# A change to a kernel

A Trainium2 kernel in Tile. Each change is traced through the code before it is run; then its result is given, and at the end why.

## The inputs

From the reference program:

~~~python
kernel_name = 'mk_conv_seq_d1_conv_nchw512_3e84c6'
def setup_inputs(seed: int = 0):
    np.random.seed(seed)
    _w = jnp.asarray
    def _rec_inputs():
        import jax
        import jax.numpy as jnp
        _gk = jax.random.key(seed)
        x = -0.0001732 + 1 * jax.random.normal(jax.random.fold_in(_gk, 1), (4, 512, 48, 48), jnp.float32)
        return x
    x = _rec_inputs()
    def _L0_conv_setup():
        import math
        import jax, jax.numpy as jnp
        import numpy as np
        EPS = 1e-05
        NUM_GROUPS = 32
        def _group_norm(x, scale, bias):
            b, c, h, w = x.shape
            xr = x.reshape(b, NUM_GROUPS, c // NUM_GROUPS, h, w)
            mean = xr.mean(axis=(2, 3, 4), keepdims=True)
            var = xr.var(axis=(2, 3, 4), keepdims=True)
            xn = ((xr - mean) * jax.lax.rsqrt(var + EPS)).reshape(b, c, h, w)
            return xn * scale[None, :, None, None] + bias[None, :, None, None]
        key = jax.random.key(seed)
        ks = jax.random.split(key, 4)
        B, C, H, W = (4, 512, 48, 48)
        return {'x': jax.random.normal(ks[0], (B, C, H, W), dtype=jnp.float32), 'gn_scale': jnp.ones((C,), dtype=jnp.float32), 'gn_bias': jnp.zeros((C,), dtype=jnp.float32), 'qkv_w': jax.random.normal(ks[1], (3 * C, C), dtype=jnp.float32) * (1.0 / math.sqrt(C)), 'qkv_b': jnp.zeros((3 * C,), dtype=jnp.float32), 'proj_w': jax.random.normal(ks[2], (C, C), dtype=jnp.float32) * (1.0 / math.sqrt(C)), 'proj_b': jnp.zeros((C,), dtype=jnp.float32), 'num_heads': 8}
    _L0_conv_all = _L0_conv_setup()
    _L0_conv_in = {k: v for k, v in _L0_conv_all.items() if k in ('gn_scale', 'gn_bias', 'qkv_w', 'qkv_b', 'proj_w', 'proj_b', )}
    del _L0_conv_all
    return {
        "x": x,
        "L0_conv_gn_scale": _L0_conv_in["gn_scale"],
        "L0_conv_gn_bias": _L0_conv_in["gn_bias"],
        "L0_conv_qkv_w": _L0_conv_in["qkv_w"],
        "L0_conv_qkv_b": _L0_conv_in["qkv_b"],
        "L0_conv_proj_w": _L0_conv_in["proj_w"],
        "L0_conv_proj_b": _L0_conv_in["proj_b"],
    }
~~~

## The kernel

This version passes the check below. Parts that the changes do not touch are left out, as marked.

~~~python
import math
from collections import deque
from contextlib import ExitStack
import numpy as np
import concourse.bass as bass
import concourse.tile as tile
from concourse import mybir
from concourse._compat import with_exitstack
from concourse.masks import make_identity
F32 = mybir.dt.float32
F32R = mybir.dt.float32r
F16 = mybir.dt.float16
I32 = mybir.dt.int32
AF = mybir.ActivationFunctionType
ALU = mybir.AluOpType
AX = mybir.AxisListType
PSUM = bass.MemoryType.PSUM
DRAM = bass.MemoryType.DRAM
B, C, T = 4, 512, 48 * 48
HEADS, D = 8, 64
GROUP = C // 32
EPS = 1e-5
P = 128
NC = C // P
NPAIR = HEADS // 2
NG = B * NPAIR
NT = T // P
SCALE = float(np.float16(1.0 / math.sqrt(math.sqrt(D))))
BURST = 3
BEHIND = 2
LAG = 2
GTB = 384
GNB = T // GTB
GTPB = GTB // P
QB = 512
QBLOCKS = [(o, min(QB, T - o)) for o in range(0, T, QB)]
NQ = len(QBLOCKS)
SUM_MIN, SUM_MAX = 256.0, 60000.0
IDLE = {"sync": 62, "scalar": 27, "gpsimd": 64, "tensor": 190}
# ... lines 40 to 51 left out
):
    nc = tc.nc
    const = ctx.enter_context(tc.tile_pool(name="const", bufs=1))
    xpool = ctx.enter_context(tc.tile_pool(name="xpool", bufs=2))
    blkp = ctx.enter_context(tc.tile_pool(name="blkp", bufs=2))
    apool = ctx.enter_context(tc.tile_pool(name="apool", bufs=5))
    ppool = ctx.enter_context(tc.tile_pool(name="ppool", bufs=4))
    work = ctx.enter_context(tc.tile_pool(name="work", bufs=2))
    ps_s = ctx.enter_context(tc.tile_pool(name="ps_s", bufs=2, space=PSUM))
    ps_av = ctx.enter_context(tc.tile_pool(name="ps_av", bufs=1, space=PSUM))
    ps_m = ctx.enter_context(tc.tile_pool(name="ps_m", bufs=2, space=PSUM))
    ps_w = ctx.enter_context(tc.tile_pool(name="ps_w", bufs=1, space=PSUM))
    def load_x(b):
        chunks = []
        for c in range(NC):
            t = xpool.tile([P, T], F32, tag=f"x{c}", name=f"x_{b}_{c}")
            for h in range(2):
                cols = bass.ts(h, T // 2)
                nc.sync.dma_start(t[:, cols], x[b, bass.ts(c, P), cols])
            chunks.append(t)
        return chunks
    xs = {0: load_x(0)}
    gsc = const.tile([P, NC], F32, name="gsc")
    gbi = const.tile([P, NC], F32, name="gbi")
    bqkv = const.tile([P, 3 * NC], F32, name="bqkv")
    bproj = const.tile([P, NC], F32, name="bproj")
    wqkv = const.tile([P, NC, 3 * C], F32, name="wqkv")
    wproj = const.tile([P, NC, C], F32, name="wproj")
# ... lines 80 to 83 left out
    for part in (1, 0, 2):
# ... lines 85 to 89 left out
    ident = const.tile([P, P], F16, name="ident")
    make_identity(nc, ident)
    gmat = const.tile([P, P // GROUP, GROUP], F32, name="gmat")
# ... lines 93 to 104 left out
    mhalf = const.tile([P, NC], F32, name="mhalf")
    nc.gpsimd.memset(mhalf, -0.5)
    bqk = const.tile([P, 2 * NC], F32, name="bqk")
    nc.vector.tensor_scalar(bqk, bqkv[:, : 2 * NC], SCALE, None, ALU.mult)
    kq = []
    for s in range(2):
        ke = const.tile([P, T], F16, name=f"ke{s}")
        ko = const.tile([P, T], F16, name=f"ko{s}")
        qe = const.tile([P, T], F16, name=f"qe{s}")
        qo = const.tile([P, T], F16, name=f"qo{s}")
        vv = const.tile([P, NT, 2, D + 1], F16, name=f"vv{s}")
# ... lines 116 to 121 left out
    sums = []
    for s in range(2):
        t = const.tile([P, GTB], F32, name=f"sums{s}")
# ... lines 125 to 127 left out
    def norm_items(b):
        mv = work.tile([P, NC, 2], F32, tag="mv", name=f"mv_{b}")
        items = []
        def chunk(c):
            st = work.tile([P, GNB, 6], F32, tag="st", name=f"st_{b}_{c}")
            for j in range(GNB):
                nc.vector.bn_stats(st[:, j, :], xs[b][c][:, bass.ts(j, GTB)])
            nc.vector.bn_aggr(mv[:, c, :], st.rearrange("p j s -> p (j s)"))
        def finish():
            pm = ps_w.tile([P, NC], F32, tag="pw", name=f"gmean_{b}")
            nc.tensor.matmul(pm, gmat2, mv[:, :, 0], start=True, stop=True)
            mean = work.tile([P, NC], F32, tag="gmean", name=f"mean_{b}")
            nc.vector.tensor_copy(mean, pm)
            dev = work.tile([P, NC], F32, tag="gdev", name=f"dev_{b}")
            nc.vector.tensor_tensor(dev, mv[:, :, 0], mean, ALU.subtract)
            dev2 = work.tile([P, NC], F32, tag="gdev2", name=f"dev2_{b}")
            nc.vector.tensor_tensor(dev2, dev, dev, ALU.mult)
            var = work.tile([P, NC], F32, tag="gvar", name=f"var_{b}")
            nc.vector.tensor_tensor(var, mv[:, :, 1], dev2, ALU.add)
            pv = ps_w.tile([P, NC], F32, tag="pw", name=f"gvar_{b}")
            nc.tensor.matmul(pv, gmat2, var, start=True, stop=True)
            veps = work.tile([P, NC], F32, tag="veps", name=f"veps_{b}")
            nc.vector.tensor_scalar(veps, pv, EPS, None, ALU.add)
            rstd = work.tile([P, NC], F32, tag="rstd", name=f"rstd_{b}")
            nc.gpsimd.tensor_tensor(rstd, veps, mhalf, ALU.pow)
            ga = work.tile([P, NC], F32, tag="ga", name=f"ga_{b}")
            nc.vector.tensor_tensor(ga, rstd, gsc, ALU.mult)
            mga = work.tile([P, NC], F32, tag="mga", name=f"mga_{b}")
            nc.vector.tensor_tensor(mga, mean, ga, ALU.mult)
            gb = work.tile([P, NC], F32, tag="gb", name=f"gb_{b}")
# ... lines 158 to 163 left out
    def pair_items(g):
        b, pr = divmod(g, NPAIR)
        ke, ko, qe, qo, vv = kq[g % 2]
        hn, pw = {}, {}
        items = []
        def load_hn(key, j):
            t = blkp.tile([P, NC, GTB], F32, tag="blk", name=f"hn_{g}_{key}")
# ... lines 171 to 181 left out
        def mm(part, key, c, name):
            if c == 0:
                pw[name] = ps_w.tile([P, GTB], F32, tag="pw", name=f"{name}_{g}")
            o = part * C + pr * P
            nc.tensor.matmul(
                pw[name],
                wqkv[:, c, o : o + P],
                hn[key][:, c, :],
                start=(c == 0),
                stop=(c == NC - 1),
            )
        def project(part, key, name, done):
            for c in range(NC):
                def one(c=c):
                    mm(part, key, c, name)
                    if c == NC - 1:
                        done(pw[name])
                items.append((0.64, one))
        def put_qk(part, j, even, odd):
            def done(ps):
                col = part * NPAIR + pr
                for lo, t in ((0, even), (D, odd)):
                    nc.scalar.activation(
                        t[lo : lo + D, bass.ts(j, GTB)],
                        ps[lo : lo + D, :],
                        AF.Identity,
                        bias=bqk[lo : lo + D, col : col + 1],
                        scale=SCALE,
                    )
            return done
        def put_v(j):
            def done(ps):
                vt = work.tile([P, GTB], F16, tag="vt", name=f"vt_{g}_{j}")
                col = 2 * NPAIR + pr
                nc.scalar.activation(vt, ps, AF.Identity, bias=bqkv[:, col : col + 1])
                pt = ps_w.tile([P, GTPB, 2, D], F16, tag="pw", name=f"vtr_{g}_{j}")
                for i in range(GTPB):
                    nc.tensor.transpose(
                        pt[:, i, :, :].rearrange("p h d -> p (h d)"),
                        vt[:, bass.ts(i, P)],
                        ident,
                    )
                nc.vector.tensor_copy(vv[:, bass.ts(j, GTPB), :, 0:D], pt)
            return done
        def max_tile(j, i, s, mx):
            t0 = (j * GTPB + i) * P
            for h, (q, k) in enumerate(((qe, ke), (qo, ko))):
                lo = h * D
                pm = ps_m.tile([P, GTB], F32, tag="pm", name=f"pm_{g}_{j}_{i}_{s}_{h}")
# ... lines 231 to 238 left out
        def put_max(j, mx):
            nm = work.tile([P, 2, GTPB], F32, tag="nm", name=f"nm_{g}_{j}")
            nc.vector.tensor_reduce(nm, mx, AX.X, ALU.max, negate=True)
            hl = work.tile([P, 2, GTPB, 2], F16, tag="hl", name=f"hl_{g}_{j}")
            nc.vector.tensor_copy(hl[:, :, :, 0], nm)
            nc.vector.tensor_tensor(hl[:, :, :, 1], nm, hl[:, :, :, 0], ALU.subtract)
            pt = ps_w.tile([P, GTB], F32, tag="pw", name=f"mt_{g}_{j}")
# ... lines 246 to 258 left out
        for j in range(GNB):
# ... lines 260 to 263 left out
            def new_mx(j=j, mx=mx):
                mx[0] = work.tile([P, 2, GTPB, GNB], F32, tag="mx", name=f"mx_{g}_{j}")
# ... lines 266 to 275 left out
    def proj_items(b, j):
        cols = bass.ts(j, GTB)
        at, pw = {}, {}
        def load():
            at[0] = blkp.tile([P, NC, GTB], F32, tag="blk", name=f"a32_{b}_{j}")
            for c in range(NC):
                nc.gpsimd.tensor_copy(at[0][:, c, :], atts[b * NPAIR + c][:, cols])
        def one(o, c):
            if c == 0:
                pw[o] = ps_w.tile([P, GTB], F32, tag="pw", name=f"pr_{b}_{j}_{o}")
# ... lines 286 to 303 left out
    def attend(g, items):
        ke, ko, qe, qo, vv = kq[g % 2]
        heads = ((ke, qe, D + 2), (ko, qo, P))
        att = apool.tile([P, T], F16, tag="att", name=f"att_{g}")
# ... lines 308 to 310 left out
        done, nxt = 0.0, 0
        pt, av, avs = {}, {}, {}
        def scores(k):
            j, h, s = steps[k]
            kk, qq, rows = heads[h]
            ps = ps_s.tile([P, 2, 512], F32, tag="ps", name=f"ps_{g}_{k}")
            for i in range(2):
                nc.tensor.matmul(
                    ps[:, i, :GTB],
                    kk[0:rows, bass.ts(2 * s + i, P)],
                    qq[0:rows, bass.ts(j, GTB)],
                    start=True,
                    stop=True,
                )
            pt[k] = ppool.tile([P, 2, GTB], F16, tag="p", name=f"p_{g}_{k}")
            nc.scalar.activation(pt[k], ps[:, :, :GTB], AF.Exp)
        def values(k):
            j, h, s = steps[k]
            if s == 0:
                av[0] = ps_av.tile([D + 1, GTB], F32, tag="av", name=f"av_{g}_{j}_{h}")
            for i in range(2):
                nc.tensor.matmul(
                    av[0],
                    vv[:, 2 * s + i, h, :],
                    pt[k][:, i, :],
                    start=(s == 0 and i == 0),
                    stop=(s == NT // 2 - 1 and i == 1),
                )
            del pt[k]
            if s < NT // 2 - 1:
                return
            if h == 0:
                avs[j] = work.tile([P, GTB], F32, tag="avs", bufs=3, name=f"avs_{g}_{j}")
            sm = sums[(j // 2) % 2]
            r = 32 * (2 * (j % 2) + h)
            nc.vector.tensor_copy(avs[j][h * D : (h + 1) * D, :], av[0][0:D, :])
            nc.scalar.copy(sm[r : r + 1, :], av[0][D : D + 1, :])
            if h == 0 or j % 2 == 0:
                return
            inv = work.tile([P, GTB], F32, tag="inv", name=f"inv_{g}_{j}")
            nc.vector.reciprocal(inv[0:97, :], sm[0:97, :])
            for jj in (j - 1, j):
                r = 64 * (jj % 2)
                ib = work.tile([P, GTB], F32, tag="ib", name=f"ib_{g}_{jj}")
# ... lines 355 to 358 left out
                )
        n = len(steps)
        for k in range(n + LAG):
            if k < n:
                scores(k)
            share = total * (k + 1) / (n - 4)
            while nxt < len(items) and done <= share:
                w, run = items[nxt]
                run()
                done += w
                nxt += 1
            if k >= LAG:
                values(k - LAG)
        while nxt < len(items):
            items[nxt][1]()
            nxt += 1
    def merged(items, at_block):
        found = []
        for it in items:
            if it[0] == "block":
                found += at_block(it[1])
            else:
                found.append(it)
        return found
    nothing = lambda j: []
    for _, run in norm_items(0) + merged(pair_items(0), nothing):
        run()
    last = B * NPAIR - 1
    for g in range(last + 1):
        b, pr = divmod(g, NPAIR)
        items = []
        if pr == 1 and b + 1 < B:
            xs[b + 1] = load_x(b + 1)
        if pr == 2 and b + 1 < B:
            items += norm_items(b + 1)
        if g < last:
            at_block = nothing
            if pr == 0 and b > 0:
# ... lines 397 to 415 left out
):
    nc = tc.nc
    RES = NC
    const = ctx.enter_context(tc.tile_pool(name="const", bufs=1))
    xpool = ctx.enter_context(tc.tile_pool(name="xpool", bufs=1))
    qkp = ctx.enter_context(tc.tile_pool(name="qkp", bufs=3))
    vpool = ctx.enter_context(tc.tile_pool(name="vpool", bufs=1))
    apool = ctx.enter_context(tc.tile_pool(name="apool", bufs=2 * NPAIR - 1))
    ppool = ctx.enter_context(tc.tile_pool(name="ppool", bufs=3))
    work = ctx.enter_context(tc.tile_pool(name="work", bufs=2))
    small = ctx.enter_context(tc.tile_pool(name="small", bufs=2))
    dram = ctx.enter_context(tc.tile_pool(name="dram", bufs=4, space=DRAM))
    ps_s = ctx.enter_context(tc.tile_pool(name="ps_s", bufs=3, space=PSUM))
    ps_av = ctx.enter_context(tc.tile_pool(name="ps_av", bufs=1, space=PSUM))
    ps_w = ctx.enter_context(tc.tile_pool(name="ps_w", bufs=1, space=PSUM))
    hn = {}
    SPARE = {(1, 2): lambda c: ("res", RES), (1, 3): lambda c: (f"a32_{c}", 1)}
    def load_x(b, j, c, engine):
        o, n = QBLOCKS[j]
        name = f"x_{b}_{c}_{j}"
        if (b, j) in SPARE:
            tag, bufs = SPARE[b, j](c)
            t = work.tile([P, n], F32, tag=tag, bufs=bufs, name=name)
        else:
            t = xpool.tile([P, n], F32, tag=f"x{c}_{j}", name=name)
        engine.dma_start(t, x[b, bass.ts(c, P), o : o + n])
        hn[b, c, j] = t
    def load_block(b, j):
        for c in range(NC):
            load_x(b, j, c, nc.sync)
    gsc = const.tile([P, NC], F32, name="gsc")
    gbi = const.tile([P, NC], F32, name="gbi")
    bqkv = const.tile([P, 3 * NC], F32, name="bqkv")
    bproj = const.tile([P, NC], F32, name="bproj")
    wqkv = const.tile([P, NC, 3 * C], F32, name="wqkv")
# ... lines 451 to 453 left out
    nc.gpsimd.dma_start(bproj, proj_b)
    def load_w(part, cols, engine):
        cols = slice(part * C + cols.start, part * C + cols.stop)
        engine.dma_start(
            wqkv[:, :, cols], qkv_wT[:, cols].rearrange("(c p) o -> p c o", p=P)
        )
    for c in range(NC):
        for j in range(NQ):
            load_x(0, j, c, nc.scalar if c == 0 and j % 2 else nc.sync)
        if c == 0:
            load_w(1, slice(0, P), nc.scalar)
            load_w(0, slice(0, P), nc.scalar)
    load_w(1, slice(P, C), nc.sync)
    load_w(0, slice(P, C), nc.sync)
    load_w(2, slice(0, C), nc.sync)
    bv = const.tile([P, C], F32, name="bv")
    brow = dram.tile([1, C], F32, tag="brow", bufs=1, name="brow")
    nc.sync.dma_start(
        brow.rearrange("a (n p) -> a n p", p=P),
        qkv_b[:, 2 * NC :].rearrange("p n -> n p").unsqueeze(0),
    )
    nc.sync.dma_start(bv, brow.to_broadcast((P, C)))
    whi = const.tile([P, NC, C], F32R, name="whi")
    wlo = const.tile([P, NC, C], F32R, name="wlo")
    wproj = {}
    def load_wproj(c):
        wproj[c] = work.tile([P, C], F32, tag="res", bufs=RES, name=f"wproj_{c}")
        nc.sync.dma_start(wproj[c], proj_wT[bass.ts(c, P), :])
    def split_wproj(c):
        w = wproj.pop(c)
        nc.vector.tensor_copy(whi[:, c, :], w)
        nc.vector.tensor_tensor(
            wlo[:, c, :], w, whi[:, c, :].bitcast(F32), ALU.subtract
        )
    mhalf = const.tile([P, 2], F32, name="mhalf")
    nc.gpsimd.memset(mhalf, -0.5)
    ones = const.tile([P, 1], F32, name="ones")
    nc.gpsimd.memset(ones, 1.0)
    ones16 = const.tile([P, D], F16, name="ones16")
    nc.gpsimd.memset(ones16, 1.0)
    share = const.tile([P, P // GROUP, GROUP], F32, name="share")
# ... lines 495 to 505 left out
    fine = const.tile([P, 2 * QB // P], F32, name="fine")
    nc.gpsimd.memset(fine, 1.0)
    alone = [True]
    def chain_bank(name):
        if alone[0]:
            return ps_s.tile([P, 2, QB], F32, tag="ps", name=name)[:, 0, :]
        return ps_w.tile([P, QB], F32, tag="pw", name=name)
    def small_bank(name):
        return ps_w.tile([P, QB], F32, tag="pw", name=name)
    stat, coef, ab = {}, {}, {}
    ALL = range(NC)
    SQ = 32
    NGROUP = SQ // GROUP
    moments = const.tile([P, 3, SQ], F32, name="moments")
    nc.gpsimd.memset(moments, 1.0)
    def stats(b, j, c):
        if b not in stat:
            stat[b] = small.tile([P, NC, NQ, 6], F32, tag="st", bufs=1, name=f"st_{b}")
        nc.vector.bn_stats(stat[b][:, c, j, :], hn[b, c, j])
    def aggregate(b, chunks=ALL):
        for c in chunks:
            nc.vector.bn_aggr(
                moments[:, 1:, c], stat[b][:, c].rearrange("p j s -> p (j s)")
            )
    def small_tile(n, tag):
        return small.tile([P, n], F32, tag=tag, bufs=1, name=tag)
    def group_scale(b, chunks=ALL):
# ... lines 533 to 539 left out
        veps = small_tile(NGROUP, "veps")
        nc.vector.tensor_scalar(veps, grouped[:, :, 1], EPS, None, ALU.add)
        rstd = small_tile(NGROUP, "rstd")
        nc.gpsimd.tensor_tensor(rstd, veps, mhalf, ALU.pow)
        both = small_tile(SQ * 2, "both").rearrange("p (s c) -> p s c", s=2)
        spread = both.rearrange("p s (g j) -> p s g j", g=NGROUP)
        nc.vector.tensor_copy(
            spread[:, 0], grouped[:, :, 0:1].to_broadcast((P, NGROUP, GROUP))
        )
        coef[b, chunks[0]] = both, spread, rstd
    def coefficients(b, chunks=ALL):
        both, spread, rstd = coef.pop((b, chunks[0]))
        nc.vector.tensor_copy(
            spread[:, 1], rstd.unsqueeze(2).to_broadcast((P, NGROUP, GROUP))
        )
        cols = small_tile(SQ * 2, "cols").rearrange("p (s c) -> p s c", s=2)
        nc.vector.transpose(cols, both)
        cs = slice(chunks[0], chunks[-1] + 1)
        ga, mga, gb = (
            small.tile([P, NC], F32, tag=f"{n}{chunks[0] % 2}", name=f"{n}_{b}")[:, cs]
# ... lines 560 to 566 left out
    def scale_bias(c, tag, col, mg):
        ga, gb = (small_tile(1, f"{n}_{tag}") for n in ("ga", "gb"))
        nc.vector.tensor_tensor(ga, col, gsc[:, c : c + 1], ALU.mult)
        nc.vector.tensor_scalar(gb, col, mg, gbi[:, c : c + 1], ALU.mult, ALU.add)
        ab[0, c] = ga, gb
    def shifted(c, tag, mean):
        mg = small_tile(1, f"mg_{tag}")
        nc.vector.scalar_tensor_tensor(
            mg, mean, -1.0, gsc[:, c : c + 1], ALU.mult, ALU.mult
        )
        return mg
    def by_scalar(t, scale, bias):
        nc.scalar.activation(t, t, AF.Identity, bias=bias, scale=scale)
    def by_vector(t, scale, bias):
        nc.vector.tensor_scalar(t, t, scale, bias, ALU.mult, ALU.add)
    def first_group(meanwhile):
        c = 0
# ... lines 584 to 586 left out
        pv = ps_s.tile([P, 2, QB], F32, tag="ps", name="first_vars")[:, 0, 0:1]
        dev, dev2, veps, rstd = (
            small_tile(1, f"first_{n}") for n in ("dev", "dev2", "veps", "rstd")
        )
        nc.tensor.matmul(pm, by, mean, start=True, stop=True)
        nc.tensor.matmul(pv, by, var, start=True, stop=False)
        nc.vector.tensor_tensor(dev, mean, pm, ALU.subtract)
        nc.vector.tensor_tensor(dev2, dev, dev, ALU.mult)
        nc.tensor.matmul(pv, by, dev2, start=False, stop=True)
        mg = shifted(c, "a", pm)
        small_first, then = hn[0, c, NQ - 1], hn[0, c, 0]
        by_scalar(small_first, gsc[:, c : c + 1], mg)
        by_scalar(then, gsc[:, c : c + 1], mg)
        nc.vector.tensor_scalar(veps, pv, EPS, None, ALU.add)
        nc.gpsimd.tensor_tensor(rstd, veps, mhalf[:, 0:1], ALU.pow)
        meanwhile()
# ... lines 603 to 605 left out
        for j in range(1, NQ - 1):
            by_scalar(hn[0, c, j], *ab[0, c])
    def next_group(c):
        tag = "ab"[c % 2]
        def by_group(t):
            return t.rearrange("p (g j) -> p g j", g=NGROUP)
        def to_channels(t):
            return t.unsqueeze(2).to_broadcast((P, NGROUP, GROUP))
        aggregate(0, (c,))
        turned = small_tile(SQ * 3, "turned")
# ... lines 616 to 619 left out
        veps, rstd = small_tile(NGROUP, "veps"), small_tile(NGROUP, "rstd")
        nc.vector.tensor_scalar(veps, grouped[:, :, 1], EPS, None, ALU.add)
        nc.gpsimd.tensor_tensor(rstd, veps, mhalf, ALU.pow)
        means, mean_cols = small_tile(SQ, "means"), small_tile(SQ, "mean_cols")
        nc.vector.tensor_copy(by_group(means), to_channels(grouped[:, :, 0]))
        nc.vector.transpose(mean_cols, means)
        mg = shifted(c, tag, mean_cols[:, c : c + 1])
        first = hn[0, c, NQ - 1]
        by_scalar(first, gsc[:, c : c + 1], mg)
        scales, cols = small_tile(SQ, "scales"), small_tile(SQ, "cols")
        nc.vector.tensor_copy(by_group(scales), to_channels(rstd))
        nc.vector.transpose(cols, scales)
        by_scalar(first, cols[:, c : c + 1], gbi[:, c : c + 1])
        scale_bias(c, tag, cols[:, c : c + 1], mg)
        for j in range(NQ - 1):
            by_scalar(hn[0, c, j], *ab[0, c])
    def norm(b, j, c):
        t = hn[b, c, j]
        ga, gb = ab[b, c]
        nc.vector.tensor_scalar(t, t, ga, gb, ALU.mult, ALU.add)
    def piece(us, run, first=False, last=False, when=None):
        return [us, run, first, last, when, 0, NG]
    def chain_pieces(us, one, steps):
        def run(chunks):
            for c in chunks:
                one(c)
        return [
            piece(us * len(chunks), lambda chunks=chunks: run(chunks), i == 0, last)
            for i, chunks in enumerate(steps)
            for last in (i == len(steps) - 1,)
        ]
    idle_left = dict(IDLE)
    def idle_once(*engines):
        for engine in engines:
            if idle_left[engine] > 0:
                idle_left[engine] -= 1
                getattr(nc, engine).nop("place", nofuse=True)
    HALVES = (range(NC // 2), range(NC // 2, NC))
    WHOLE = (range(NC),)
    qk = {}
    def qk_steps(g, part, j, bank=None):
# ... lines 661 to 663 left out
        def one(c):
            if g not in qk:
                qk[g] = [
                    qkp.tile([P, T], F16, tag=a, name=f"{a}_{g}") for a in ("q", "k")
                ]
            if c == 0 and bank is None:
                pw[0] = chain_bank(f"pqk_{g}_{part}_{j}")
            w0 = part * C + pr * P
            for lo in (0, D):
                nc.tensor.matmul(
                    pw[0][lo : lo + D, :n],
                    wqkv[:, c, w0 + lo : w0 + lo + D],
                    hn[b, c, j],
                    start=(c == 0),
                    stop=(c == NC - 1),
                )
                idle_once("tensor")
            def evacuate():
                col = part * NPAIR + pr
                nc.vector.tensor_scalar(
                    qk[g][part][:, o : o + n],
                    pw[0][:, :n],
                    bqkv[:, col : col + 1],
                    SCALE,
                    ALU.add,
                    ALU.mult,
                )
            if bank is not None:
                return evacuate
            if c == NC - 1:
                evacuate()
        return one
    def qk_chain(g, part, j):
        n = QBLOCKS[j][1]
        steps = qk_steps(g, part, j)
        return chain_pieces(n / 600.0, steps, HALVES if n == QB else WHOLE)
    vv = {}
    def v_chain(b, half, i):
        cols = bass.ts(half, C // 2)
        pw = {}
        def one(a):
            if a == 0:
                if i == 0:
                    vv[b, half] = vpool.tile(
                        [P, NT, C // 2], F16, tag=f"v{half}", name=f"v{half}_{b}"
                    )
                pw[0] = chain_bank(f"pv_{b}_{half}_{i}").rearrange(
                    "p (a n) -> p a n", a=2
                )
            at = (i + a) * P % QB
            for c in range(NC):
                for lo in (0, D):
                    nc.tensor.matmul(
                        pw[0][lo : lo + D, a, :],
                        hn[b, c, i * P // QB][:, at + lo : at + lo + D],
                        wqkv[:, c, 2 * C + half * C // 2 :][:, : C // 2],
                        start=(c == 0),
                        stop=(c == NC - 1),
                    )
            if a == 1:
                nc.vector.tensor_tensor(
                    vv[b, half][:, i : i + 2, :],
                    pw[0],
                    bv[:, cols].unsqueeze(1).to_broadcast((P, 2, C // 2)),
                    ALU.add,
                )
        return chain_pieces(1.72, one, (range(1), range(1, 2)))
# ... lines 731 to 740 left out
    def rows_of(dram_tensor, b, j, chunks):
        o, n = QBLOCKS[j]
        found = dram_tensor[b, chunks[0] * P : (chunks[-1] + 1) * P, o : o + n]
        return found.rearrange("(m p) n -> p m n", p=P)
    def residual(b, j, chunks):
        n = QBLOCKS[j][1]
        if in_two(b, j):
            tag = f"x{chunks[0]}_{(j - NQ + 2) % 3}"
            xt = xpool.tile([P, QB], F32, tag=tag, name=f"r_{b}_{j}_{chunks[0]}")
        else:
            xt = work.tile(
                [P, QB], F32, tag="res", bufs=RES, name=f"r_{b}_{j}_{chunks[0]}"
            )
        xt = xt.rearrange("p (m n) -> p m n", n=n)
        nc.sync.dma_start(xt, rows_of(x, b, j, chunks))
        res[b, j, chunks[0]] = xt
    def in_two(b, j):
        return b == B - 1 and j >= NQ - 3
    def left_over(b, j):
        return b == B - 1 and j >= NQ - 2
    divided = [-1]
    def beside_exps():
        return range(NC - 1 if divided[0] == now[0] else NC // 2, NC)
    EARLY = range(2)
    def att32(b, j, pairs=range(NC), beside=None):
        o, n = QBLOCKS[j]
        for c in pairs:
            if left_over(b, j):
                t = xpool.tile([P, n], F32R, tag=f"x{c}_{j}", name=f"a32_{b}_{j}_{c}")
            elif in_two(b, j) and c in EARLY:
                t = xpool.tile(
                    [P, n], F32R, tag=f"x{2 * c + 1}_1", name=f"a32_{b}_{j}_{c}"
                )
            else:
                t = work.tile(
# ... lines 776 to 781 left out
            else:
                nc.scalar.copy(at32[b, j, c], source)
    def proj_chain(b, j, m, ps, pairs=range(NC)):
        n = QBLOCKS[j][1]
        steps = [(c, w) for c in pairs for w in (whi, wlo)]
        for i, (c, w) in enumerate(steps):
            nc.tensor.matmul(
                ps[:, :n],
                w[:, c, bass.ts(m, P)],
                at32[b, j, c],
                start=(i == 0),
                stop=(i == len(steps) - 1),
            )
    FIRST, LAST = range(NC - 1), range(NC - 1, NC)
    def proj_run(b, j, chunks, pairs=range(NC), bank=None):
        n = QBLOCKS[j][1]
        if bank is None:
            bank = chain_bank(f"pr_{b}_{j}_{chunks[0]}")
        places = [bank[:, i * n : (i + 1) * n] for i in range(len(chunks))]
        for m, ps in zip(chunks, places):
            proj_chain(b, j, m, ps, pairs)
        xt = res[b, j, chunks[0]]
        def evacuate():
            if pairs == LAST:
                ps = bank[:, : len(chunks) * n].rearrange("p (m n) -> p m n", n=n)
                nc.vector.tensor_tensor(xt, ps, xt, ALU.add)
            else:
                for i, m in enumerate(chunks):
                    bias = bproj[:, m : m + 1]
                    nc.vector.scalar_tensor_tensor(
                        xt[:, i], places[i], bias, xt[:, i], ALU.add, ALU.add
                    )
        def store(engine=nc.sync):
            engine.dma_start(rows_of(out, b, j, chunks), xt)
        return evacuate, store
    def proj_piece(b, j, chunks, pairs=range(NC), ahead=None):
        def run():
            evacuate, store = proj_run(b, j, chunks, pairs)
            evacuate()
            if pairs == LAST:
                finished.add((j, chunks[0]))
            if pairs != FIRST:
                loads.append((now[0] + 1, store))
            if ahead is not None:
                loads.append((now[0] + 1, ahead))
        return piece(QB / 290.0 * len(pairs) / NC, run, True, True)
    def proj_pieces(b, j):
        def ahead(k):
            if k < len(proj_list) and not in_two(b, proj_list[k][0]):
                residual(b, *proj_list[k])
        def begin():
            if in_two(b, j):
                att32(b, j, LAST)
            elif (b, j) == (B - 1, 0):
                att32(b, j, range(len(EARLY), NC))
            else:
                att32(b, j)
            if j == 0:
                ahead(0)
                ahead(1)
# ... lines 842 to 848 left out
    nothing = const.tile([1, 1], I32, name="nothing")
    nc.gpsimd.memset(nothing, 0)
    def expect_end(*engines):
        taken = nc.values_load(
            nothing[0:1, 0:1],
            engines=engines,
            min_val=0,
            max_val=1,
            skip_runtime_bounds_check_because="it is a constant",
        )
        tc.mark_branch_hint_location("fallback", taken, engines)
    open_sums = set()
    av, acc, pts, avx, sums, rowd, ibs = {}, {}, {}, {}, {}, {}, {}
    stream = []
    for g in range(NG):
        for j, (o, n) in enumerate(QBLOCKS):
            count = NT * n // QB // BURST
            stream += [(g, j, k, k == count - 1) for k in range(count)]
    per_pair = len(stream) // NG
    per_batch = per_pair * NPAIR
    def scores(u, ahead_of_last=None):
        g, j, k, _ = u
        o, n = QBLOCKS[j]
        per = QB // n
        qt, kt = qk[g]
        pt = ppool.tile([P, BURST, 2, QB], F16, tag="p", name=f"p_{g}_{j}_{k}")
        for r in range(BURST):
            if r == BURST - 1 and ahead_of_last:
                ahead_of_last()
            ps = ps_s.tile([P, 2, QB], F32, tag="ps", name=f"ps_{g}_{j}_{k}_{r}")
            for a in range(per):
                i = (k * BURST + r) * per + a
                for h in range(2):
                    rows = slice(h * D, (h + 1) * D)
                    nc.tensor.matmul(
                        ps[:, h, a * n : (a + 1) * n],
                        kt[rows, bass.ts(i, P)],
                        qt[rows, o : o + n],
                        start=True,
                        stop=True,
                    )
            nc.scalar.activation(pt[:, r], ps, AF.Exp)
        pts[u] = pt
    def values(u):
        g, j, k, last = u
        b, pr = divmod(g, NPAIR)
        o, n = QBLOCKS[j]
        per = QB // n
        pt = pts.pop(u)
        if k == 0:
            if j == 0:
                atts[g] = apool.tile([P, T], F16, tag="att", name=f"att_{g}")
            av[0] = ps_av.tile([P, QB], F32, tag="av", name=f"av_{g}_{j}")
        for r in range(BURST):
            for a in range(per):
                i = (k * BURST + r) * per + a
                for h in range(2):
                    lo = h * D
                    nc.tensor.matmul(
                        av[0][lo : lo + D, :n],
                        vv[b, pr // 2][:, i, pr % 2 * P + lo : pr % 2 * P + lo + D],
                        pt[:, r, h, a * n : (a + 1) * n],
                        start=(i == 0),
                        stop=(i == NT - 1),
                    )
        if last and u is not stream[-1]:
            avx[g, j] = work.tile([P, QB], F32, tag="avx", name=f"avx_{g}_{j}")
            nc.vector.tensor_copy(avx[g, j][:, :n], av[0][:, :n])
    joins = deque()
    def add(u):
        g, j, k, last = u
        pt = pts[u]
        if k == 0:
            acc[g, j] = [pt]
            return
        if j >= NQ - 2 and g == NG - 1 and (last or j == NQ - 1):
            acc[g, j].append(pt)
            return
        before = acc[g, j][0]
        if k == 1:
            acc[g, j] = [
                work.tile(
                    [P, BURST, 2, QB], F16, tag="acc", bufs=1, name=f"acc_{g}_{j}"
                )
            ]
        t = acc[g, j][0]
        nc.vector.tensor_tensor(t, before, pt, ALU.add)
        if last:
            acc[g, j] = [t[:, :1]]
            def join(r):
                nc.vector.tensor_tensor(t[:, 0], t[:, 0], t[:, r], ALU.add)
            for r in range(1, BURST - 1):
                join(r)
            joins.append(lambda: join(BURST - 1))
    def add_up(g, j, bank=None, more=False):
        o, n = QBLOCKS[j]
        per = QB // n
        sl = bank
        if bank is None:
            sl = ps_av.tile([P, QB], F32, tag="av", name=f"sl_{g}_{j}")
# ... lines 949 to 954 left out
        for i, (t, r, a) in enumerate(steps):
            for h in range(2):
                lo = h * D
                nc.tensor.matmul(
                    sl[lo : lo + D, :n],
                    ones16,
                    t[:, r, h, a * n : (a + 1) * n],
                    start=(i == 0 and (g, j) not in open_sums),
                    stop=(i == len(steps) - 1 and not more),
                )
        if more:
            acc[g, j] = []
            open_sums.add((g, j))
        return sl
    def rows(g, j, sl):
        o, n = QBLOCKS[j]
        sx = work.tile([P, QB], F32, tag="rows", name=f"slx_{g}_{j}")
        nc.vector.tensor_copy(sx[:, :n], sl[:, :n])
        sm = small.tile([P, 2, QB // P], F32, tag="sums", name=f"sums_{g}_{j}")
        for h in range(2):
            nc.sync.dma_start(sm[:, h, : n // P], sx[h * D : h * D + 1, :n])
        sums[g, j] = sm
        return sx
    def divide_here(g, j, source, products, engine):
        o, n = QBLOCKS[j]
        inv = work.tile([P, QB], F32, tag="rows", name=f"inv_{g}_{j}")
        nc.vector.reciprocal(inv[:, :n], source[:, :n])
        engine.tensor_tensor(
            atts[g][:, o : o + n], products[:, :n], inv[:, :n], ALU.mult
        )
    def check_sums(g, j):
        n = QBLOCKS[j][1]
        sm = sums[g, j][:, :, : n // P]
        ok = fine.rearrange("p (h i) -> p h i", h=2)[:, :, : n // P]
        for op, limit in ((ALU.is_ge, SUM_MIN), (ALU.is_le, SUM_MAX)):
            t = small.tile([P, 2, QB // P], F32, tag="in", name=f"in_{g}_{j}")
            t = t[:, :, : n // P]
            nc.gpsimd.tensor_scalar(t, sm, limit, None, op)
            nc.gpsimd.tensor_tensor(ok, ok, t, ALU.mult)
    def invert(g, j):
        n = QBLOCKS[j][1]
        per = n // P
        inv = small.tile([P, 2, QB // P], F32, tag="inv", name=f"inv_{g}_{j}")
        nc.vector.reciprocal(inv[:, :, :per], sums[g, j][:, :, :per])
        row = dram.tile([2, QB], F32, tag="row", name=f"row_{g}_{j}")
        nc.sync.dma_start(
            row[:, :n].rearrange("h (p i) -> p h i", i=per), inv[:, :, :per]
        )
        rowd[g, j] = row
    def spread(g, j):
        n = QBLOCKS[j][1]
        row = rowd.pop((g, j))
        ib = work.tile([P, QB], F32, tag="rows", name=f"ib_{g}_{j}")
        for h in range(2):
            nc.sync.dma_start(
                ib[h * D : (h + 1) * D, :n], row[h : h + 1, :n].to_broadcast((D, n))
            )
        ibs[g, j] = ib
    def divide(g, j):
        divided[0] = now[0]
        o, n = QBLOCKS[j]
        nc.gpsimd.tensor_tensor(
            atts[g][:, o : o + n],
            avx.pop((g, j))[:, :n],
            ibs.pop((g, j))[:, :n],
            ALU.mult,
        )
    beside = []
    def put(pieces, after=0, need=NG):
        for p in pieces:
            p[5], p[6] = after, need
        beside.extend(pieces)
    def put_run(run, *args, when=None, after=0):
        put([piece(0.05, lambda: run(*args), when=when)], after)
    def reload(b, j):
        def run():
            load_block(b, j)
            n = now[0] + 3
            for c in range(NC):
                tasks.append((n, 0.65, lambda c=c: stats(b, j, c)))
            if j == NQ - 1:
                tasks.append((n, 0.65, lambda: aggregate(b)))
                power = lambda: group_scale(b)
                powers.add(power)
                tasks.append((n, 1.2, power))
                tasks.append((n, 0.9, lambda: coefficients(b)))
                for jj in range(NQ):
                    for c in range(NC):
                        run = lambda jj=jj, c=c: normalize(b, jj, c)
                        tasks.append((n, 0.55, run))
        loads.append((now[0] + 1, run))
    def normalize(b, j, c):
        norm(b, j, c)
        normed[b, j, c] = now[0]
    def do_tasks(room):
        while tasks and tasks[0][0] <= now[0] and room > 0:
            if tasks[0][2] in powers and copies_next():
                break
            _, us, run = tasks.popleft()
            run()
            room -= us
    powers = set()
    def copies_next():
        return any(p[0] == 0.0 and p[5] <= now[0] for p in beside[:2])
    def put_qk(g, part, blocks=range(NQ)):
        for j in blocks:
            put(qk_chain(g, part, j), (g - 2) * per_pair - 1, g)
    def put_v(b, half, tiles=range(0, NT, 2)):
        for i in tiles:
            g = b * NPAIR + 2 * half
            pieces = v_chain(b, half, i)
            last = (b, i * P // QB, NC - 1)
            if half == 0:
                pieces[0][4] = lambda last=last: normed.get(last, now[0]) < now[0]
            put(pieces, (g - 2) * per_pair + 1, g)
    ends = [i for i, u in enumerate(stream) if u[3]]
    projs = {(b, j): proj_pieces(b, j) for b in range(B) for j in range(NQ)}
    def ready(b, j):
        if b < B - 1:
            return BEHIND + 6
        return BEHIND + (4 if j == NQ - 3 else 5)
    def put_convert(b, j):
        end = ends[((b + 1) * NPAIR - 1) * NQ + j]
        put(projs[b, j][0], end + ready(b, j))
    def put_proj(b, j, ahead=None):
        end = ends[((b + 1) * NPAIR - 1) * NQ + j]
        for p in projs[b, j][1]:
            if ahead:
                put_run(*ahead.pop(0))
            put([p], end + ready(b, j) + 1)
    def put_first(b, j, ahead):
        for jj, chunks in proj_list:
            if jj == j:
                if ahead:
                    put_run(*ahead.pop(0))
                put([proj_piece(b, j, chunks, FIRST)])
    for b in range(B):
# ... lines 1092 to 1107 left out
        tiles = {j: range(o // P, (o + n) // P, 2) for j, (o, n) in enumerate(QBLOCKS)}
        for j in early:
            put_v(b, 1, tiles[j])
        if b == B - 1:
# ... lines 1112 to 1115 left out
            THIRD = range(len(EARLY), NC - 1)
# ... lines 1117 to 1124 left out
            ]
            ahead.append((att32, b, NQ - 2, THIRD))
            for j in range(NQ):
                put_proj(old, j, ahead)
# ... lines 1129 to 1131 left out
            ahead = [
                (att32, b, NQ - 3, THIRD),
                (att32, b, NQ - 1, THIRD),
                *((att32, b, 0, (c,), True) for c in EARLY),
            ]
            for j in (NQ - 2, NQ - 3, NQ - 1):
# ... lines 1138 to 1161 left out
            put_proj(old, NQ - 1)
        put_qk(g + 4, 1)
        put_qk(g + 4, 0)
        put_qk(g + 5, 1)
        put_qk(g + 5, 0)
    busy = ppool.tile([P, 2, QB], F16, tag="p", name="busy")
    nc.vector.memset(busy[:, 0, :], 1.0)
    def keep_busy(count, idle):
        for _ in range(count):
            nc.tensor.matmul(
                idle, busy[:, 0, :P], busy[:, 0, :], start=True, stop=True
            )
    keep_busy(16, ps_av.tile([P, QB], F32, tag="av", name="idle"))
    for j in range(NQ):
        stats(0, j, 0)
    aggregate(0, (0,))
    def meanwhile():
        keep_busy(4, ps_av.tile([P, QB], F32, tag="av", name="idle_again"))
        stats(0, 0, 1)
    first_group(meanwhile)
    eight = [(1, j) for j in (NQ - 1, *range(NQ - 1))] + [(0, j) for j in range(8 - NQ)]
    banks = [
        t[:, i, :]
        for k in range(3)
        for t in (ps_s.tile([P, 2, QB], F32, tag="ps", name=f"ps_{k}"),)
        for i in range(2)
    ]
    banks.append(ps_av.tile([P, QB], F32, tag="av", name="first_av"))
    banks.append(small_bank("first_w"))
    chains = [qk_steps(0, *a, bank) for a, bank in zip(eight, banks)]
    for c in range(NC):
        if c + 1 < NC:
            for j in range(NQ):
                if (j, c) != (0, 0):
                    stats(0, j, c + 1)
            next_group(c + 1)
        for i, chain in enumerate(chains):
            evacuate = chain(c)
            if c == NC - 1 and i % 2 == 1:
                before()
                evacuate()
            before = evacuate
    for j in range(8 - NQ, NQ):
        for p in qk_chain(0, 0, j):
            p[1]()
    for i in range(0, NT, 2):
        for p in v_chain(0, 0, i):
            p[1]()
    alone[0] = False
    credit = [0.0]
    kinds = mybir.EngineType
    def issue():
        us, run = beside.pop(0)[:2]
        run()
        credit[0] -= us
    def fill(n):
        idle = beside and beside[0][4] and not beside[0][4]()
        if ended(n - 1):
            room = 1.1 if idle else 0.0
        elif ended(n - BEHIND - 1) or ended(n - BEHIND - 2):
            room = 1.1 if idle else 0.5
        else:
            room = 2.4 if idle else 1.1
        do_tasks(room)
        rate, work = 0.0, 0.0
        for us, _, _, _, _, _, need in beside:
            work += us
            left = min(need * per_pair, len(stream) - 4) - n
            rate = max(rate, work / max(left, 1))
        credit[0] = min(credit[0] + rate, 4.0)
        closed = False
        while beside:
            us, _, first, last, when, after, _ = beside[0]
            if after > n or (first and closed) or (when and not when()):
                break
            if us > 0.1 and credit[0] < (0.0 if first and last else us / 2):
                break
            issue()
            closed = closed or last
    def wanted(g):
        while any(p[6] <= g for p in beside):
            while loads:
                loads.popleft()[1]()
            while tasks:
                tasks.popleft()[2]()
            issue()
            credit[0] = max(credit[0], 0.0)
    ended = lambda n: 0 <= n < len(stream) and stream[n][3]
    end = len(stream)
    soon = ends[-3:-1]
    def block_at(n):
        return stream[n][:2] if ended(n) and n not in soon else None
    def load_due(n):
        while loads and loads[0][0] <= n:
            loads.popleft()[1]()
    for n in range(end):
# ... lines 1258 to 1263 left out
        inside = n - BEHIND == soon[1]
        scores(stream[n], (lambda: values(stream[n - BEHIND])) if inside else None)
        if summed:
            rows(*summed, add_up(*summed))
            load_due(n)
        if inside:
            expect_end(kinds.DVE)
        if n > 0:
            add(stream[n - 1])
        filled = summed or n - BEHIND - 1 in soon
        if filled:
# ... lines 1275 to 1288 left out
        if n - BEHIND in soon:
            g, j = stream[n - BEHIND][:2]
            sx = rows(g, j, add_up(g, j))
            if n - BEHIND == soon[1]:
                divide_here(g, j, sx, avx[g, j], nc.gpsimd)
# ... lines 1294 to 1306 left out
    def last_banks(name):
        return ps_s.tile([P, 2, QB], F32, tag="ps", name=name)
# ... lines 1309 to 1311 left out
    sl = held[:, 0, :]
    add_up(g, j, sl, more=True)
    add(stream[-1])
    expect_end(kinds.PE)
    values(stream[-1])
    add_up(g, j, sl)
    ahead, todo = todo[: len(beside)], todo[len(beside) :]
    assert len(todo) == NC + 2 and len(ahead) in (1, 2)
    def last_run(k, bank=None):
        return proj_run(b, *k, LAST, bank)
    def beyond(k, name, tag):
        bank = chain_bank(name)
        _, store = last_run(k, bank)
        t = xpool.tile([P, QB], F32, tag=tag, name=f"beyond_{name}")
        xt = res[b, k[0], k[1][0]].rearrange("p m n -> p (m n)")
        def copy():
            nc.scalar.copy(t, bank)
        def finish():
            nc.gpsimd.tensor_tensor(xt, t, xt, ALU.add)
            return store
        return copy, finish
    expect_end(kinds.SP)
    inv = work.tile([P, QB], F32, tag="rows", name=f"inv_{g}_{j}")[:, :n]
    nc.vector.reciprocal(inv, sl[:, :n])
    o = QBLOCKS[j][0]
    nc.vector.tensor_tensor(atts[g][:, o : o + n], av[0][:, :n], inv, ALU.mult)
    copy, finish = beyond(ahead[0], "ahead_0", "x0_3")
    copy()
# ... lines 1340 to 1342 left out
    for i, k in enumerate(todo[:NC]):
        if i % 2 == 0:
            banks = last_banks(f"rest_{i}")
        ends_of.append(last_run(k, banks[:, i % 2, :]))
    expect_end(kinds.Activation)
    att32(b, j, LAST)
    if len(ahead) > 1:
        copy, later = beyond(ahead[1], "ahead_1", "x1_3")
        copy()
    every = fine.shape[1] + n
    fines = work.tile([P, QB], F32, tag="rows", name="fines")[:, :every]
    nc.gpsimd.tensor_scalar(fines[:, :n], inv, 1.0 / SUM_MAX, None, ALU.is_ge)
    ok = work.tile([P, QB], F32, tag="avx", name="ok")[:, :n]
    nc.gpsimd.tensor_scalar(ok, inv, 1.0 / SUM_MIN, None, ALU.is_le)
    nc.gpsimd.tensor_tensor(fines[:, :n], fines[:, :n], ok, ALU.mult)
    nc.gpsimd.tensor_copy(fines[:, n:], fine)
    if len(ahead) > 1:
        store_ahead = later()
    last_av = ps_av.tile([P, QB], F32, tag="av", name="last_av")
    for k, bank in zip(todo[NC:], (held[:, 1, :], last_av)):
        ends_of.append(last_run(k, bank))
    good = small.tile([P, 1], F32, tag="good", bufs=1, name="good")
    pf = small_bank("count")[:1, :1]
    for i, (evacuate, store) in enumerate(ends_of):
        evacuate()
        store(nc.scalar if i % 2 else nc.sync)
        if i == NC:
            nc.vector.tensor_reduce(good, fines, AX.X, ALU.add)
            nc.tensor.matmul(pf, good, ones, start=True, stop=True)
    if len(ahead) > 1:
        store_ahead()
    nc.vector.tensor_scalar(flag, pf, P * every - 0.5, None, ALU.is_lt)
@with_exitstack
def group_norm_attention(ctx: ExitStack, tc: tile.TileContext, *args):
    nc = tc.nc
    keep = ctx.enter_context(tc.tile_pool(name="keep", bufs=1))
    flag = keep.tile([1, 1], I32, name="flag")
# ... lines 1380 to 1399 left out
):
    import concourse.bacc as bacc
    from concourse.bass_utils import run_bass_kernel_spmd
    def columns(v):
        return np.ascontiguousarray(np.asarray(v).reshape(-1, P).T)
# ... lines 1405 to 1414 left out
    args = [
        nc.dram_tensor(n, a.shape, mybir.dt.from_np(a.dtype), kind="ExternalInput").ap()
        for n, a in arrays.items()
    ]
    out = nc.dram_tensor("out_dram", (B, C, T), F32, kind="ExternalOutput").ap()
# ... lines 1420 to 1424 left out
~~~

## The check

Each version is built for the chip and then run in the instruction-level simulator with its race detector on. The run must end, and the outputs must be finite and agree with the reference within bounds. A version can fail by a data race, a semaphore race, a deadlock, NaN or inf, wrong values, a read of memory that it has not written, or a refusal by the build. The simulator fills memory that was never written with NaN and refuses most reads of bytes that still belong to an earlier tile. Tile gives a tile its slot at its first write; tiles of one tag take their slots in the order in which the code first writes them, while other ready work may be reordered; a deadlock over slots is found when the kernel is built. The race detector takes semaphore waits and drains, with what follows from them, as order. Queue order serves between TensorE's matmuls and transposes, except in the row-tile case below; on another engine it does not order a compute instruction's write after an earlier compute instruction's read, whatever the distance. It also counts as data races, when nothing orders them, two engines on one PSUM bank and 32-partition quadrant, reads included; two matmuls from different row tiles of one tiling mode into one bank and quadrant; and two Pool instructions in which different Q7 cores both read or both write the same 16 partitions, the cores being counted from each operand's start partition. A wait on an engine's compute instruction covers its earlier compute instructions. Most reads of SBUF or PSUM bytes last written under another tensor's name are refused, padding included.

## Change 1, to the kernel above

~~~diff
--- before.py
+++ after.py
@@ -1204,7 +1204,49 @@
     for j in range(8 - NQ, NQ):
         for p in qk_chain(0, 0, j):
             p[1]()
-    for i in range(0, NT, 2):
+    def v_row(half_bank, b, half, i, part, first, last):
+        rows = slice(part * D, (part + 1) * D)
+        bankv = half_bank.rearrange("p (a n) -> p a n", a=2)
+        out = []
+        for a in range(2):
+            at = (i + a) * P % QB
+            for c in range(NC):
+                out.append((bankv[:, a, :], hn[b, c, i * P // QB][rows, at : at + P],
+                    wqkv[rows, c, 2 * C + half * C // 2 :][:, : C // 2],
+                    first and a == 0 and c == 0, last and a == 1 and c == NC - 1))
+        return out
+    for i in range(0, NT - 2, 4):
+        slot = ps_s.tile([P, 2, QB], F32, tag="ps", name=f"vp_{i}")
+        if i == 0:
+            vv[0, 0] = vpool.tile([P, NT, C // 2], F16, tag="v0", name="v0_0")
+        prev = None
+        for step in range(2):
+            la = v_row(slot[:, 0, :], 0, 0, i, step, step == 0, step == 1)
+            lb = v_row(slot[:, 1, :], 0, 0, i + 2, 1 - step, step == 0, step == 1)
+            got = []
+            for xa, xb in zip(la, lb):
+                for o_, w_, m_, st, sp in (xa, xb):
+                    if step == 1 and len(got) == 0:
+                        pass
+                    mm = nc.tensor.matmul(o_, w_, m_, start=st, stop=sp)
+                    got.append(mm)
+            if step == 0:
+                for mm in got[-2:]:
+                    pass
+                dummy = ps_av.tile([P, QB], F32, tag="av", name=f"dm_{i}")
+                for lo in (0, D):
+                    nc.tensor.matmul(dummy[lo : lo + D], busy[:, 0, :D], busy[:, 0, :], start=True, stop=True)
+                firsts = None
+            elif 0:
+                pass
+        for q in range(2):
+            nc.vector.tensor_tensor(
+                    vv[0, 0][:, i + 2 * q : i + 2 * q + 2, :],
+                    slot[:, q, :].rearrange("p (a n) -> p a n", a=2),
+                    bv[:, 0 : C // 2].unsqueeze(1).to_broadcast((P, 2, C // 2)),
+                    ALU.add,
+                )
+    for i in range(NT - 2, NT, 2):
         for p in v_chain(0, 0, i):
             p[1]()
     alone[0] = False
~~~

### Trace

1. The diff has one hunk, at the start-up V projection for `b = 0`, `half = 0`.
- It adds `v_row`, which lists matmuls over 64 contraction rows: stationary `hn[b, c, ...][rows, at : at + P]`, moving `wqkv[rows, c, ...]`, output `bankv[:, a, :]` on all 128 partitions.
- It adds a loop `i` in `range(0, NT - 2, 4)` with `slot` from `ps_s` (tag "ps", two banks), `vv[0, 0]` (tag "v0") and `dummy` from `ps_av` (tag "av").
- It adds two matmuls into `dummy` after step 0 and two VectorE adds into `vv[0, 0]`.
- The old `v_chain` loop shrinks to `range(NT - 2, NT, 2)`.

2. Are all token tiles covered? NT = 2304/128 = 18, so `i` = 0, 4, 8, 12 and each trip handles pairs `i` and `i + 2`: tiles 0 to 15. The remaining loop runs `i = 16`, tiles 16 and 17. `v_chain` allocates only under `if i == 0`, so at 16 it uses the tile made by the new loop. All 18 tiles are written under "v0_0".

3. Indices into `hn`. Trip 0: `la` has block 0 and `at` = 0, 128; `lb` gets `i = 2`, block 256 // 512 = 0, `at` = 256, 384. Trip 8: block 2 for both. Trip 12: `la` block 1536 // 512 = 3, `at` = 0, 128; `lb` block 1792 // 512 = 3, `at` = 256, 384, ending at column 512. In bounds. `wqkv` columns are 1024 to 1279, loaded by `load_w(2, slice(0, C), nc.sync)`.

4. Operand legality. Both operands are F32 in SBUF, 64 partitions starting at 0 or 64, the same start for both. The stationary side has 128 columns, the moving side 256, and the output is [128, 256] fp32, 1 KiB, half of one bank. The Trainium skill, "TensorE: Matmul & The Clock Gate", states that the row tile position follows the start partition of the two operands and may be 0, 32, 64 or 96. Rows 0:64 and 64:128 are therefore two different row tiles of one 64-row, 128-column mode. The VectorE add has one PSUM input and one SBUF input, shapes [128, 2, 256], F16 output in SBUF. No printed operand breaks a hardware rule.

5. Slots. Before the loop the three "ps" slots held `ps_0` to `ps_2` and the `chain_bank` tiles, all evacuated in earlier code. "av" has one slot: `first_av` is released after its evacuation, then `dm_0`, `dm_4`, `dm_8`, `dm_12` follow, each written and never read. No release waits on a later instruction, so no cycle forms. PSUM and SBUF totals are unchanged, as no tag is new and no tile is larger. `busy` holds one of three "p" slots and `busy[:, 0, :]` was set by the memset; no `scores` call comes before these reads.

6. Banks and row tiles, trip `i = 0`. Name bank A = `slot[:, 0, :]`, bank B = `slot[:, 1, :]`.
- Step 0: `la` has `part = 0` (rows 0:64) into A; `lb` has `part = 1 - 0 = 1` (rows 64:128) into B. 16 matmuls alternate A, B. Different row tiles meet different banks here.
- Then two `dummy` matmuls, 128 rows by 64 columns, into the "av" bank.
- Step 1: `la` has `part = 1` (rows 64:128) into A; `lb` has `part = 0` into B.
So bank A, all four quadrants, is written from row tile 0 in step 0 and from row tile 64 in step 1. Bank B has the reverse.

7. Does anything order the step 0 writes of A before the step 1 writes of A? The Trainium skill, "PSUM — Partial Sum Buffer", states that different row tiles cannot access one bank at the same time and that software must synchronise them; it also records a collision error or wrong sums when they do. The check accepts queue order between TensorE instructions except across row tiles, and counts this pair as a data race. Only a semaphore wait or a drain would serve. The printed lines hold neither: `for mm in got[-2:]: pass` does nothing, `firsts = None` does nothing, and `prev` is unused.

8. Can the `dummy` matmuls close it? They are TensorE instructions, not waits or drains. Their inputs come from `busy`, written by VectorE long before. The first may wait for the "av" slot: at `i = 0` on the VectorE evacuation of `first_av`, later on the release of the previous `dummy`. Both waits cover only TensorE work issued before this trip's step 0, since `dm_0` precedes step 0 of trip 4. No wait covers the step 0 matmuls of the same trip. Within one tile, Tile gives two TensorE instructions queue order only. The first matmul of step 1, rows 64:128 into A columns 0:256, is thus unordered against step 0's writes there. This is met on trip 0 and on every trip after.

9. Why does `scores` not meet the same rule? It writes `ps[:, h, ...]` from `rows = slice(h * D, (h + 1) * D)`, so each row tile keeps its own bank of the slot. The new code swaps the banks between steps, which is the difference.

10. Accumulation flags, in case the order held. `start` is `first and a == 0 and c == 0`: one start per bank. That matmul clears the bits of the whole bank on all four quadrants and writes columns 0:256. The first `a = 1` matmul finds clear bits on columns 256:512 and overwrites; the later ones add. Step 1 has no start and adds on both halves. Each element receives 4 chunks by 2 row halves, the full 512 channels. The same PSUM page of the Trainium skill lists this single-start idiom on disjoint columns as working. The sums would be right, so wrong values and NaN are not expected from the flags. Whether the builder checks groups whose first matmul lacks `start` is not shown.

11. Evacuation. `q = 0` reads A into tiles `i, i + 1`; `q = 1` reads B into `i + 2, i + 3`, matching `la` and `lb`. Tile orders these cross-engine reads after the matmuls, and the next use of the slot after the reads. `bv[:, 0 : C // 2]` equals `cols` for half 0, written by the earlier DMA.

12. Removed work: `v_chain` for `i` = 0 to 14, with its per-pair bank waits. The new `slot` tiles carry equivalent allocation waits. The lines of `first_group` and `qk_steps` that are left out do not decide any step above.

13. Weighing. Coverage, bounds, slots and flags close. The unordered writes from two row tiles into one bank and quadrant follow from the printed lines on every schedule, first at `i = 0`, step 1. A builder refusal over the start flags is possible but unsupported by any printed line. The forecast is a data race on PSUM bank A of `vp_0`.

Verdict before the run: it fails with a data race (chance of passing: 12 in 100).

### Result

The version failed with a data race.

~~~text
PsumBankConflict: PSUM bank conflict (core 0): PE WRITE(vp_0_513) and the earlier PE WRITE(vp_0_513) both use PSUM bank 0, partitions 0-31, and nothing orders them: the earlier instruction is PE instruction #138 and engine PE is only synchronized with PE instructions through #105. PSUM collision: two Tensor Engine matmuls from different row tiles (stationary operands at SBUF partitions 0 and 64, tiling mode 64x128) write the same PSUM bank quadrant (partitions 0-127 and 0-127) without ordering. The PE array runs different row tiles of one tiling mode concurrently; on trn2 this is NRT error 1004 (PSUM_COLLISION) at 4 or more fp32 columns per matmul and silently wrong sums at 1-2 columns.
Prior Instruction I-529 :  PE Matmult out=[dt.float32@vp_0_513_set+256:[[1024, 128], [1, 256]]] in=[dt.float32@wqkv_100_set+5632:[[6144, 64], [1, 256]], dt.float32@x_0_3_0_137_set+128:[[512, 64], [1, 128]]] start_tensor_calc=False stop_tensor_calc=False tile_size=(64, 128) tile_position=(0, 0) 
Current Instruction I-534 :  PE Matmult out=[dt.float32@vp_0_513_set:[[1024, 128], [1, 256]]] in=[dt.float32@wqkv_100_set+394240:[[6144, 64], [1, 256]], dt.float32@x_0_0_0_105_set+32768:[[512, 64], [1, 128]]] start_tensor_calc=False stop_tensor_calc=False tile_size=(64, 128) tile_position=(64, 0) 
~~~

## Trying a fix

Steps 6 to 8 found this fault. I-529 is step 0's `lb` from partition 0 (columns 256 to 511) into bank B, and I-534 is step 1's `lb` from partition 64, both in `vp_0`. The message meets bank B first. Here each row tile gets its own bank, and VectorE sums the halves.

~~~diff
--- before.py
+++ after.py
@@ -1214,14 +1214,16 @@
                 out.append((bankv[:, a, :], hn[b, c, i * P // QB][rows, at : at + P],
                     wqkv[rows, c, 2 * C + half * C // 2 :][:, : C // 2],
-                    first and a == 0 and c == 0, last and a == 1 and c == NC - 1))
+                    first and c == 0, last and c == NC - 1))
         return out
     for i in range(0, NT - 2, 4):
-        slot = ps_s.tile([P, 2, QB], F32, tag="ps", name=f"vp_{i}")
+        slots = [
+            ps_s.tile([P, 2, QB], F32, tag="ps", name=f"vp_{i}_{q}") for q in range(2)
+        ]
         if i == 0:
             vv[0, 0] = vpool.tile([P, NT, C // 2], F16, tag="v0", name="v0_0")
         prev = None
         for step in range(2):
-            la = v_row(slot[:, 0, :], 0, 0, i, step, step == 0, step == 1)
-            lb = v_row(slot[:, 1, :], 0, 0, i + 2, 1 - step, step == 0, step == 1)
+            la = v_row(slots[step][:, 0, :], 0, 0, i + 2 * step, 0, True, True)
+            lb = v_row(slots[step][:, 1, :], 0, 0, i + 2 * step, 1, True, True)
             got = []
             for xa, xb in zip(la, lb):
@@ -1241,8 +1243,17 @@
                 pass
         for q in range(2):
+            summand = work.tile(
+                [P, QB], F32, tag="rows", name=f"vr_{i}_{q}"
+            ).rearrange("p (a n) -> p a n", a=2)
+            nc.vector.tensor_tensor(
+                    summand,
+                    slots[q][:, 0, :].rearrange("p (a n) -> p a n", a=2),
+                    bv[:, 0 : C // 2].unsqueeze(1).to_broadcast((P, 2, C // 2)),
+                    ALU.add,
+                )
             nc.vector.tensor_tensor(
                     vv[0, 0][:, i + 2 * q : i + 2 * q + 2, :],
-                    slot[:, q, :].rearrange("p (a n) -> p a n", a=2),
-                    bv[:, 0 : C // 2].unsqueeze(1).to_broadcast((P, 2, C // 2)),
+                    slots[q][:, 1, :].rearrange("p (a n) -> p a n", a=2),
+                    summand,
                     ALU.add,
                 )
~~~

Bank 0 of each slot now sees only row tile 0 and bank 1 only row tile 64, and reuse waits for VectorE's reads. Each column half starts and stops its own group, as in `v_chain`. Two of three "ps" slots are live, and the F32 summand uses the existing "rows" tag at its usual size, so no space is added. The remaining risk is a fault the race hid, perhaps around the unread `dummy`, which is judged small. Chance of passing: 87 in 100.

The patched version passed the check.

The run confirms the cure, in the simulator and not on a chip: each row tile keeps its own bank, with no order added. It gives up the bank swap and summing both halves in PSUM, for a second "ps" slot and two more VectorE adds a trip; `dummy` stays, still written and never read. The cause's "`lb` from partition 0" and "The message meets bank B first" are false: both writes are `la`'s, into bank A.

## Why change 1 failed

The rule is in the Trainium skill, "PSUM — Partial Sum Buffer": writes from different row tiles of one tiling mode into one bank and quadrant need synchronisation by software, even where their columns are disjoint. Before the change `v_chain` contracted over all 128 rows, so each bank had one row tile; its two column tiles may share a bank. Overlapping writes of this kind give error 1004 on trn2 at 256 columns. Whether the 128-row `dummy` matmuls would keep the pair apart on a chip was not run.

The trace in hindsight. Steps 6 to 8 decided it and hold. The later write in the message is the one that step 8 names, the first matmul of step 1; the earlier is step 0's last `la` matmul, into columns 256:512 of the same bank, which the bank rule covers equally. Step 8's account of the waits on the "av" slot was an inference, and the message agrees with it. One doubt of steps 10 and 13 is settled: the build let the groups whose first matmul lacks `start` through to the simulator. The patched version starts and stops a group on each column half.

To carry over. When a change splits a contraction into row tiles of 64 or 32 rows, list for each PSUM bank and quadrant which row tiles write it. Within one tiling mode, keep one row tile to each bank and quadrant, or find a semaphore wait or drain at each switch of row tile. Filler matmuls in between are not counted as order by the race detector.
